# Filler matmuls on the Tensor engine through the last iteration of the token and attention pipeline

A Trainium2 kernel in raw Bass, reviewed for correctness before it was run.

## The reference

~~~python
import numpy as np
import jax
import jax.numpy as jnp
def _softmax(x, axis=-1):
    return jax.nn.softmax(x, axis=axis)
def _gelu(x):
    return jax.nn.gelu(x, approximate=True)
def _silu(x):
    return jax.nn.silu(x)
def _sigmoid(x):
    return jax.nn.sigmoid(x)
def _layernorm(x, axis=-1, eps=1e-05):
    m = jnp.mean(x, axis=axis, keepdims=True)
    v = jnp.var(x, axis=axis, keepdims=True)
    return (x - m) / jnp.sqrt(v + eps)
def _scatter_add(tgt, idx, src, axis=0):
    return tgt.at[idx].add(src)
def _segment_sum(src, seg, n):
    return jax.ops.segment_sum(src, seg, n)
kernel_name = 'mk_vit_tower_d1_tok_img512_r4_b47b0b'
def setup_inputs(seed: int=0):
    np.random.seed(seed)
    _w = jnp.asarray
    def _rec_inputs():
        import jax
        import jax.numpy as jnp
        _rk = jax.random.key(seed)
        x = -0.000147625 + 0.999875 * jax.random.normal(jax.random.fold_in(_rk, 1), (128, 3, 224, 224), jnp.float32)
        return x
    x = _rec_inputs()
    def _L0_tok_setup():
        import jax, jax.numpy as jnp
        import numpy as np
        N_PATCHES = 8
        PATCH = 28
        C = 3
        IN_D = C * PATCH * PATCH
        HID = 128
        SEQ = N_PATCHES * N_PATCHES + 1
        def _positional_embedding(seq_len, dim):
            i = np.arange(seq_len)[:, None].astype(np.float32)
            j = np.arange(dim)[None, :].astype(np.float32)
            ang = i / np.power(100000.0, j / dim)
            pe = np.where(j % 2 == 0, np.sin(ang), np.cos(ang))
            return jnp.asarray(pe, dtype=jnp.float32)
        key = jax.random.key(seed)
        k1, k2, k3, k4 = jax.random.split(key, 4)
        B = 64
        X = jax.random.normal(k1, (B, C, 224, 224), dtype=jnp.float32)
        bound = 1.0 / np.sqrt(IN_D)
        W = jax.random.uniform(k2, (HID, IN_D), minval=-bound, maxval=bound, dtype=jnp.float32)
        b = jax.random.uniform(k3, (HID,), minval=-bound, maxval=bound, dtype=jnp.float32)
        class_token = jax.random.uniform(k4, (1, HID), dtype=jnp.float32)
        pos_embed = _positional_embedding(SEQ, HID)
        return {'X': X, 'W': W, 'b': b, 'class_token': class_token, 'pos_embed': pos_embed}
    _L0_tok_all = _L0_tok_setup()
    _L0_tok_in = {k: v for k, v in _L0_tok_all.items() if k in ('W', 'b', 'class_token', 'pos_embed')}
    del _L0_tok_all
    def _L0_attn_setup():
        import jax, jax.numpy as jnp
        import numpy as np
        L, B = (512, 8)
        SIZE, NUM_HEADS, QK, V, MAXPOS = (128, 4, 128, 256, 512)
        LN_EPS = 1e-05
        def _multihead_damped_ema(x, p_raw, a_raw, beta, gamma, omega):
            length = x.shape[0]
            residual = x * omega
            xT = jnp.transpose(x, (1, 2, 0))
            p = jax.nn.sigmoid(p_raw)
            q = 1.0 - p * jax.nn.sigmoid(a_raw)
            vander = jnp.arange(length, dtype=x.dtype)[None, None, :] * jnp.log(q)
            kernel = p * beta * jnp.exp(vander)
            scaling = gamma.shape[1] ** (-0.5)
            k = jnp.einsum('dhl,dh->dl', kernel, gamma * scaling)
            n = 2 * length
            out = jnp.fft.irfft(jnp.fft.rfft(xT, n=n) * jnp.fft.rfft(k, n=n), n=n)[..., :length]
            return jax.nn.relu(jnp.transpose(out, (2, 0, 1)) + residual)
        def _simple_rel_pos_bias(w, length, max_positions):
            rel = jnp.arange(length)[None, :] - jnp.arange(length)[:, None]
            return w[max_positions - 1 + rel]
        key = jax.random.key(seed)
        ks = jax.random.split(key, 16)
        n = lambda k, sh, s=0.02: jax.random.normal(k, sh, dtype=jnp.float32) * s
        return {'x': jax.random.normal(ks[0], (L, B, SIZE), dtype=jnp.float32), 'proj_v_w': n(ks[1], (V, SIZE)), 'proj_v_b': jnp.zeros((V,), jnp.float32), 'proj_mx_w': n(ks[2], (QK + V + 2 * SIZE, SIZE)), 'proj_mx_b': jnp.zeros((QK + V + 2 * SIZE,), jnp.float32), 'proj_h_w': n(ks[3], (SIZE, V)), 'proj_h_b': jnp.zeros((SIZE,), jnp.float32), 'qk_weight': n(ks[4], (2, QK)), 'qk_bias': jnp.zeros((2, QK), jnp.float32), 'damping_factor': n(ks[5], (SIZE, NUM_HEADS, 1), 0.2), 'decay_factor': n(ks[6], (SIZE, NUM_HEADS, 1), 0.2), 'ema_expansion': n(ks[7], (SIZE, NUM_HEADS, 1), 1.0), 'ema_kernel_proj': n(ks[8], (SIZE, NUM_HEADS), 1.0), 'ema_residual_w': n(ks[9], (SIZE,), 1.0), 'rel_pos_bias_w': n(ks[10], (2 * MAXPOS - 1,)), 'ln_w': jnp.ones((SIZE,), jnp.float32), 'ln_b': jnp.zeros((SIZE,), jnp.float32)}
    _L0_attn_all = _L0_attn_setup()
    _L0_attn_in = {k: v for k, v in _L0_attn_all.items() if k in ('proj_v_w', 'proj_v_b', 'proj_mx_w', 'proj_mx_b', 'proj_h_w', 'proj_h_b', 'qk_weight', 'qk_bias', 'damping_factor', 'decay_factor', 'ema_expansion', 'ema_kernel_proj', 'ema_residual_w', 'rel_pos_bias_w', 'ln_w', 'ln_b')}
    del _L0_attn_all
    def _L0_ffn_setup():
        import jax, jax.numpy as jnp
        import numpy as np
        B, T, D = (4, 2048, 128)
        E, F, CAP = (8, 512, 1024)
        key = jax.random.key(seed)
        ks = jax.random.split(key, 6)
        s = 0.02
        return {'x': jax.random.normal(ks[0], (B, T, D), dtype=jnp.float32), 'Wr': jax.random.normal(ks[1], (D, E), dtype=jnp.float32) * s, 'W1': jax.random.normal(ks[2], (E, D, F), dtype=jnp.float32) * s, 'b1': jax.random.normal(ks[3], (E, F), dtype=jnp.float32) * s, 'W2': jax.random.normal(ks[4], (E, F, D), dtype=jnp.float32) * s, 'b2': jax.random.normal(ks[5], (E, D), dtype=jnp.float32) * s}
    _L0_ffn_all = _L0_ffn_setup()
    _L0_ffn_in = {k: v for k, v in _L0_ffn_all.items() if k in ('Wr', 'W1', 'b1', 'W2', 'b2')}
    del _L0_ffn_all
    return {'x': x, 'L0_tok_W': _L0_tok_in['W'], 'L0_tok_b': _L0_tok_in['b'], 'L0_tok_class_token': _L0_tok_in['class_token'], 'L0_tok_pos_embed': _L0_tok_in['pos_embed'], 'L0_attn_proj_v_w': _L0_attn_in['proj_v_w'], 'L0_attn_proj_v_b': _L0_attn_in['proj_v_b'], 'L0_attn_proj_mx_w': _L0_attn_in['proj_mx_w'], 'L0_attn_proj_mx_b': _L0_attn_in['proj_mx_b'], 'L0_attn_proj_h_w': _L0_attn_in['proj_h_w'], 'L0_attn_proj_h_b': _L0_attn_in['proj_h_b'], 'L0_attn_qk_weight': _L0_attn_in['qk_weight'], 'L0_attn_qk_bias': _L0_attn_in['qk_bias'], 'L0_attn_damping_factor': _L0_attn_in['damping_factor'], 'L0_attn_decay_factor': _L0_attn_in['decay_factor'], 'L0_attn_ema_expansion': _L0_attn_in['ema_expansion'], 'L0_attn_ema_kernel_proj': _L0_attn_in['ema_kernel_proj'], 'L0_attn_ema_residual_w': _L0_attn_in['ema_residual_w'], 'L0_attn_rel_pos_bias_w': _L0_attn_in['rel_pos_bias_w'], 'L0_attn_ln_w': _L0_attn_in['ln_w'], 'L0_attn_ln_b': _L0_attn_in['ln_b'], 'L0_ffn_Wr': _L0_ffn_in['Wr'], 'L0_ffn_W1': _L0_ffn_in['W1'], 'L0_ffn_b1': _L0_ffn_in['b1'], 'L0_ffn_W2': _L0_ffn_in['W2'], 'L0_ffn_b2': _L0_ffn_in['b2']}
def reference(x, L0_tok_W, L0_tok_b, L0_tok_class_token, L0_tok_pos_embed, L0_attn_proj_v_w, L0_attn_proj_v_b, L0_attn_proj_mx_w, L0_attn_proj_mx_b, L0_attn_proj_h_w, L0_attn_proj_h_b, L0_attn_qk_weight, L0_attn_qk_bias, L0_attn_damping_factor, L0_attn_decay_factor, L0_attn_ema_expansion, L0_attn_ema_kernel_proj, L0_attn_ema_residual_w, L0_attn_rel_pos_bias_w, L0_attn_ln_w, L0_attn_ln_b, L0_ffn_Wr, L0_ffn_W1, L0_ffn_b1, L0_ffn_W2, L0_ffn_b2):
    import jax
    import jax.numpy as jnp
    def _L0_tok_ref(X, W, b, class_token, pos_embed):
        import jax, jax.numpy as jnp
        import numpy as np
        N_PATCHES = 8
        PATCH = 28
        C = 3
        IN_D = C * PATCH * PATCH
        HID = 128
        SEQ = N_PATCHES * N_PATCHES + 1
        def _positional_embedding(seq_len, dim):
            i = np.arange(seq_len)[:, None].astype(np.float32)
            j = np.arange(dim)[None, :].astype(np.float32)
            ang = i / np.power(100000.0, j / dim)
            pe = np.where(j % 2 == 0, np.sin(ang), np.cos(ang))
            return jnp.asarray(pe, dtype=jnp.float32)
        B = X.shape[0]
        patches = X.reshape(B, C, N_PATCHES, PATCH, N_PATCHES, PATCH)
        patches = patches.transpose(0, 2, 4, 1, 3, 5).reshape(B, N_PATCHES * N_PATCHES, IN_D)
        tokens = jnp.einsum('bpi,hi->bph', patches, W) + b
        cls = jnp.broadcast_to(class_token[None, :, :], (B, 1, HID))
        tokens = jnp.concatenate([cls, tokens], axis=1)
        return tokens * pos_embed[None, :, :]
    def _L0_attn_ref(x, proj_v_w, proj_v_b, proj_mx_w, proj_mx_b, proj_h_w, proj_h_b, qk_weight, qk_bias, damping_factor, decay_factor, ema_expansion, ema_kernel_proj, ema_residual_w, rel_pos_bias_w, ln_w, ln_b):
        import jax, jax.numpy as jnp
        import numpy as np
        L, B = (512, 8)
        SIZE, NUM_HEADS, QK, V, MAXPOS = (128, 4, 128, 256, 512)
        LN_EPS = 1e-05
        def _multihead_damped_ema(x, p_raw, a_raw, beta, gamma, omega):
            length = x.shape[0]
            residual = x * omega
            xT = jnp.transpose(x, (1, 2, 0))
            p = jax.nn.sigmoid(p_raw)
            q = 1.0 - p * jax.nn.sigmoid(a_raw)
            vander = jnp.arange(length, dtype=x.dtype)[None, None, :] * jnp.log(q)
            kernel = p * beta * jnp.exp(vander)
            scaling = gamma.shape[1] ** (-0.5)
            k = jnp.einsum('dhl,dh->dl', kernel, gamma * scaling)
            n = 2 * length
            out = jnp.fft.irfft(jnp.fft.rfft(xT, n=n) * jnp.fft.rfft(k, n=n), n=n)[..., :length]
            return jax.nn.relu(jnp.transpose(out, (2, 0, 1)) + residual)
        def _simple_rel_pos_bias(w, length, max_positions):
            rel = jnp.arange(length)[None, :] - jnp.arange(length)[:, None]
            return w[max_positions - 1 + rel]
        length, batch, size = x.shape
        res_in = x
        value = jax.nn.relu(x @ proj_v_w.T + proj_v_b)
        ema_out = _multihead_damped_ema(x, damping_factor, decay_factor, ema_expansion, ema_kernel_proj, ema_residual_w)
        base = ema_out @ proj_mx_w.T + proj_mx_b
        residual_weight = jax.nn.sigmoid(base[..., :size])
        qk_gates = jax.nn.relu(base[..., size:size + QK + V])
        intermediate = base[..., size + QK + V:]
        qk = qk_gates[..., :QK]
        att_gate = qk_gates[..., QK:]
        qkp = qk[..., None, :] * qk_weight + qk_bias
        query = jnp.transpose(qkp[:, :, 0], (1, 0, 2))
        key_t = jnp.transpose(qkp[:, :, 1], (1, 0, 2))
        val_t = jnp.transpose(value, (1, 0, 2))
        bias = _simple_rel_pos_bias(rel_pos_bias_w, length, MAXPOS)
        scaling = QK ** (-0.5)
        scores = jnp.einsum('bld,bmd->blm', query * scaling, key_t) + bias
        attn = jax.nn.softmax(scores.astype(jnp.float32), axis=-1).astype(scores.dtype)
        wout = jnp.einsum('blm,bmv->blv', attn, val_t)
        wout = jnp.transpose(wout, (1, 0, 2))
        h = jax.nn.relu(intermediate + wout * att_gate @ proj_h_w.T + proj_h_b)
        out = res_in + residual_weight * (h - res_in)
        mu = out.mean(axis=-1, keepdims=True)
        var = ((out - mu) ** 2).mean(axis=-1, keepdims=True)
        out = (out - mu) * jax.lax.rsqrt(var + LN_EPS) * ln_w + ln_b
        return out
    def _L0_ffn_ref(x, Wr, W1, b1, W2, b2):
        import jax, jax.numpy as jnp
        import numpy as np
        B, T, D = (4, 2048, 128)
        E, F, CAP = (8, 512, 1024)
        Bb, Tt, Dd = x.shape
        N = Bb * Tt
        C = min(CAP, N)
        x_flat = x.reshape(N, Dd)
        logits = x_flat @ Wr
        probs = jax.nn.softmax(logits, axis=0)
        vals, idx = jax.lax.top_k(probs.T, C)
        selected = x_flat[idx]
        h = jax.nn.gelu(jnp.einsum('ecd,edf->ecf', selected, W1) + b1[:, None, :], approximate=False)
        out_e = jnp.einsum('ecf,efd->ecd', h, W2) + b2[:, None, :]
        weighted = vals[..., None] * out_e
        output = jnp.zeros_like(x_flat).at[idx.reshape(-1)].add(weighted.reshape(-1, Dd))
        return output.reshape(Bb, Tt, Dd)
    h = _L0_tok_ref(x, L0_tok_W, L0_tok_b, L0_tok_class_token, L0_tok_pos_embed)
    h = h + _L0_attn_ref(_layernorm(h, axis=-1), L0_attn_proj_v_w, L0_attn_proj_v_b, L0_attn_proj_mx_w, L0_attn_proj_mx_b, L0_attn_proj_h_w, L0_attn_proj_h_b, L0_attn_qk_weight, L0_attn_qk_bias, L0_attn_damping_factor, L0_attn_decay_factor, L0_attn_ema_expansion, L0_attn_ema_kernel_proj, L0_attn_ema_residual_w, L0_attn_rel_pos_bias_w, L0_attn_ln_w, L0_attn_ln_b)
    h = h + _L0_ffn_ref(_layernorm(h, axis=-1), L0_ffn_Wr, L0_ffn_W1, L0_ffn_b1, L0_ffn_W2, L0_ffn_b2)
    return h
_drawn_inputs = setup_inputs
def setup_inputs(seed=0):
    import zlib
    import numpy as np
    out = dict(_drawn_inputs(seed))
    spreads = {'L0_attn_proj_v_b': (0.0, 0.8),
     'L0_attn_proj_mx_b': (0.0, 0.1),
     'L0_attn_proj_h_b': (0.0, 0.1),
     'L0_attn_qk_bias': (0.0, 2.0),
     'L0_attn_ln_w': (1.0, 0.2),
     'L0_attn_ln_b': (0.0, 0.1)}
    factors = {'L0_attn_proj_v_w': 8.0,
     'L0_attn_proj_h_w': 8.0,
     'L0_attn_qk_weight': 64.0,
     'L0_attn_damping_factor': 8.0,
     'L0_attn_decay_factor': 8.0,
     'L0_attn_rel_pos_bias_w': 64.0,
     'L0_ffn_Wr': 64.0,
     'L0_ffn_W1': 64.0,
     'L0_ffn_b1': 64.0,
     'L0_ffn_W2': 64.0,
     'L0_ffn_b2': 64.0}
    for name, (base, spread) in spreads.items():
        noise = np.random.default_rng([zlib.crc32(name.encode()), seed]).standard_normal(out[name].shape)
        drawn = base * np.exp(spread * noise) if base else spread * noise
        out[name] = jnp.asarray(drawn.astype(out[name].dtype))
    for name, factor in factors.items():
        out[name] = (out[name] * factor).astype(out[name].dtype)
    return out
~~~

## The kernel before

This version passed the check below.

Parts that the change does not touch are left out, as marked.

~~~python
import concourse.bass as bass
from concourse import mybir
from contextlib import ExitStack
class Count:
    def __init__(self, sem, per=1):
        self.sem = sem
        self.per = per
    def done(self, n, k=None):
        return self.sem, n * self.per + (self.per if k is None else k)
def begun(n):
    return not isinstance(n, int) or n >= 0
class Group:
    def __init__(self, row, g, u, tiles, position, parity):
        self.row = row
        self.g = g
        self.u = u
        self.tiles = tiles
        self.position = position
        self.parity = parity
        self.cols = tiles * 128
def vit_tower(nc, x, tok_w, tok_b, cls_token, pos_embed, proj_v_w, proj_v_b, proj_mx_w, proj_mx_b,
              proj_h_w, proj_h_b, qk_weight, qk_bias, damping, decay, ema_expansion, ema_proj,
# ... lines 23 to 26 left out
    ALU = mybir.AluOpType
    ACT = mybir.ActivationFunctionType
    AX = mybir.AxisListType
    ds = bass.ds
    B, C, IMG, _ = x.shape
    SEQ, D = pos_embed.shape
    NP = 8
    PATCH = IMG // NP
    V = proj_v_w.shape[0]
    VC = V // 128
    QK = qk_weight.shape[1]
    HEADS = damping.shape[1]
    MAXPOS = (rel_pos_w.shape[0] + 1) // 2
    E, _, FF = w1.shape
    FC = FF // 128
    CAP = 1024
    NTOK = B * SEQ
    EPS = 1e-5
    QSCALE = QK ** -0.5
    EMA_SCALE = HEADS ** -0.5
    ROW = D + E
    SPLIT = 13
    BLOCKS = SEQ // SPLIT
    KEYS = E * SPLIT
    NKEY = BLOCKS * B
    PADS = SEQ + 1
    STEPS = 14
    ROWS = C * PATCH
    EXTRA = ROWS // 2
    KROWS = ROWS + EXTRA
    REST = 9
    PASSES = PATCH - REST
    HALF = B // 2
    NCOL = HALF * NP
    CHUNK = 16
    CHUNKS = B // CHUNK
    CCOL = CHUNK * NP
    RAWW = CHUNK * IMG
    PLANEW = PASSES * NCOL
    STAGEW = REST * 2 * CCOL
    RING = 3
    ctx = ExitStack()
    with ctx:
        def sb(name, shape, dt=F32):
            return ctx.enter_context(nc.sbuf_tensor(name, shape, dt))
        def count(name, per=1):
            return Count(ctx.enter_context(nc.semaphore(name)), per)
        XS = sb("XS", [128, 2 * PLANEW + STAGEW + RING * RAWW])
        flat = XS[:, :]
        PL = flat[:, 0:2 * PLANEW].rearrange("p (h n) -> p h n", h=2)
        AREA = REST * NCOL
        ST = flat[:, 2 * PLANEW:2 * PLANEW + STAGEW]\
            .rearrange("p (a m j r) -> p a m j r", a=2, j=REST, r=2)
        RAW = flat[:, 2 * PLANEW + STAGEW:2 * PLANEW + STAGEW + RING * RAWW].rearrange("p (a n) -> p a n", a=RING)
        WT = sb("WT", [128, PASSES, D])
        ident = sb("ident", [128, 128])
        VT = sb("VT", [128, 120])
        WvT = sb("WvT", [128, V])
# ... lines 85 to 97 left out
        LG = sb("LG", [128, SEQ, E])
        tokT = sb("tokT", [128, NP, B])
        H = sb("H", [128, 2, 4, D])
        X = sb("X", [128, 4, D])
        XT = sb("XT", [128, 2, 512])
        Vv = sb("Vv", [128, 4, V])
        Y = sb("Y", [128, 2, 512])
        ET = sb("ET", [128, 2, 512])
        QKT = sb("QKT", [128, 512])
        QT = sb("QT", [128, 512])
        GT = sb("GT", [128, VC, 512])
        TH = sb("TH", [128, 512])
        S = sb("S", [128, 4, 128])
        PT = QKT
        G = sb("G", [128, VC, 512])
        HR = QT
        OT = X[:, :, :].rearrange("p t n -> p (t n)")
        O = sb("O", [128, 4, D])
        XR = sb("XR", [128, 4, D])
# ... lines 117 to 128 left out
        WN = slab1[:, 0:C * PATCH * PATCH]
        WP = slab1[:, 2352:2352 + PASSES * 128].rearrange("p (t k) -> p t k", t=PASSES)
# ... lines 131 to 134 left out
        VN = slab1[:, at + 2 * V + 640:at + 2 * V + 640 + D]
        relN = slab1[:, at + 2 * V + 640 + D:at + 2 * V + 640 + 2 * D]
        flip = slab1[:, at + 2 * V + 640 + 2 * D:at + 2 * V + 640 + 3 * D]
        WQ = slab1[:, at + 2 * V + 640 + 3 * D:at + 2 * V + 640 + 3 * D + REST * 128].rearrange("p (j k) -> p j k", j=REST)
        assert at + 2 * V + 640 + 3 * D + REST * 128 <= PLANEW
        def rest_weight(j):
            return G[0:ROWS, j // 4, 128 * (j % 4):128 * (j % 4) + 128] if j < 8 else XR[0:ROWS, 0, :]
        R_TOKB, R_BV, R_BMX, R_BH, R_QKW, R_QKB, R_OMEGA, R_B1, R_B2, R_POS, R_CLS = \
            0, 1, 3, 8, 9, 11, 13, 14, 46, 54, 119
        def vcol(n):
            return VT[:, n:n + 1]
        def area(rows, half, a, m0=0, m1=NCOL // 2):
            if a < 2:
                v = PL[rows, half, AREA * a:AREA * a + AREA].rearrange("p (m j r) -> p m j r", j=REST, r=2)
            else:
                v = PL[rows, half, 2 * AREA:PLANEW].rearrange("p (m j r) -> p m j r", j=1, r=2)
            return v[:, m0:m1]
        spot = [0]
        def view(cols, dt=F32):
            a = spot[0]
            words = cols if dt != BF16 else (cols + 1) // 2
            spot[0] += words
            v = flat[:, a:a + words]
            return v if dt == F32 else v.bitcast(dt)
        W1s = view(2 * FF).rearrange("p (a f) -> p a f", a=2)
        W2s = view(2 * FF).rearrange("p (a c d) -> p a c d", a=2, c=FC)
        OW = flat[:, spot[0]:spot[0] + 2 * 8 * D].rearrange("p (a k d) -> p a k d", a=2, k=8)
        HT = flat[:, spot[0] + 2 * 8 * D:spot[0] + 2 * 8 * D + 2 * FC * 512]            .rearrange("p (a f n) -> p a f n", a=2, f=FC)
# ... lines 163 to 186 left out
        MB = view(E)
        mpick = view(E)
        mkey = view(1)
        DB = view(E * SEQ).rearrange("p (e s) -> p e s", e=E)
        EX = view(E * SEQ).rearrange("p (e s) -> p e s", e=E)
        PR = view(E * SEQ).rearrange("p (s e) -> p s e", e=E)
        sums = view(E)
        IS = view(E)
        spare = spot[0]
        LT = view(E * SEQ).rearrange("p (e s) -> p e s", e=E)
        EQ = view(E * SEQ).rearrange("p (e s) -> p e s", e=E)
        CL = view(E * SEQ).rearrange("p (e s) -> p e s", e=E)
        CQ = view(E * SEQ).rearrange("p (e s) -> p e s", e=E)
# ... lines 200 to 203 left out
        HI = view(E * PADS, BF16).rearrange("p (e s) -> p e s", e=E)
        LO = view(E * PADS, BF16).rearrange("p (e s) -> p e s", e=E)
# ... lines 206 to 213 left out
        IX = view(32)
        IDX = view(E * 8, I32).rearrange("p (e k) -> p e k", e=E)
        XG = [view(8 * ROW).rearrange("p (k r) -> p k r", k=8) for _ in range(2)]
        XG.append(flat[:, spare:spare + 8 * ROW].rearrange("p (k r) -> p k r", k=8))
        XGT = view(2 * 512).rearrange("p (a n) -> p a n", a=2)
        YT = view(2 * 512).rearrange("p (a n) -> p a n", a=2)
# ... lines 220 to 225 left out
        bank = [ctx.enter_context(nc.psum_tensor(f"bank{n}", [128, 512], F32)) for n in range(8)]
        TOK = [bank[0], bank[1]]
        TB0, TB1 = bank[2], bank[3]
        VB = [bank[4], bank[5]]
        DB0, DB1 = bank[6], bank[7]
        rows_d = nc.dram_tensor("token_rows", [NTOK, ROW], F32, kind="Internal").ap()
# ... lines 232 to 295 left out
        def unit(it):
            return 5.0 ** (6 - it % 7) * (1.0 if it < 7 else 2.0 ** -16)
        PARTS = ((0, 2), (2, E))
        CLS = Group(0, 0, None, 1, 0, 0)
        LAST = 2 * NP
        def first(gr):
            return isinstance(gr.g, int) and gr.g == 1
        def final(gr):
            return isinstance(gr.g, int) and gr.g == LAST
        def group(row, u):
            g = 2 * row + 1 + u
            return Group(row, g, u, 4, 4 * g - 3, 1 - u)
        SLOT = ["C 0 3", "w 0", "T a", "U b", "C 0 0", "Z b", "P b", "N a", "K 0", "X a", "E a", "C 0 1", "C 0 2",
                "W 0", "O b", "C 1 3", "w 1", "C 1 0", "A a", "H b", "C 1 1", "C 1 2", "W 1", "V a", "C 2 3", "w 2",
                "J b", "L b", "C 2 0", "C 2 1", "C 2 2", "W 2", "c a", "Y b", "C 3 3", "w 3", "d a", "F a", "M b",
                "D a", "I a", "C 3 0", "C 3 1", "C 3 2", "W 3", "v a", "Q b", "K 1", "S a", "R b"]
        AHEAD = 3
        DIRECT = range(3, CHUNKS)
        def passes_of(n):
            return PATCH if n in DIRECT else PASSES
        def passes_till(n):
            return sum(passes_of(m) for m in range(n))
        def shifted(n):
            return len([m for m in range(n % 2, n, 2) if m not in DIRECT])
        def chunk_of(i, u, place):
            if i == 0:
                return AHEAD + 4 * u + place if 4 * u + place <= CHUNKS - AHEAD else CHUNKS * NP
            return CHUNKS * i + 4 * u + 1 + place
        def slot(i, u, a, b, tokens):
            keep = []
            for entry in SLOT:
                s, *w = entry.split()
                if s == "K":
                    if tokens and u == 1:
                        keep.append((s, (int(w[0]), i)))
                elif s in "CWw":
                    n = chunk_of(i, u, int(w[0]))
                    if tokens and n < CHUNKS * NP:
                        keep.append((s, (n, *(int(v) for v in w[1:]))))
                else:
                    gr = a if w[0] == "a" else b
                    if gr:
                        keep.append((s, (gr,)))
            return keep
        block = ctx.enter_context(nc.Block())
        def run(eng, stages, tokens_at=None, last=True):
            def iteration(i, slots, tokens):
                for u, (a, b) in enumerate(slots):
                    for s, w in slot(i, u, a, b, tokens):
                        if s in stages:
                            stages[s](*w)
                        if tokens_at and tokens and s not in "KCWw":
                            tokens_at(s, i, a, u)
                    if tokens_at and tokens:
                        tokens_at("end", i, a, u)
            def pair(i):
                return (group(i - 1, 0), group(i - 2, 1)), (group(i - 1, 1), group(i - 1, 0))
            iteration(0, ((CLS, None), (None, None)), True)
            iteration(1, ((group(0, 0), CLS), (group(0, 1), group(0, 0))), True)
            for i in range(2, NP):
                iteration(i, pair(i), True)
            if last:
                iteration(NP, pair(NP), False)
                iteration(NP, ((None, group(NP - 1, 1)),), False)
        @block.sync
        def _(sp):
            def rows_of(k, hy, c):
                return x[CHUNK * k:CHUNK * k + CHUNK, c, ds(hy * PATCH, PATCH), :].rearrange("b p w -> p b w")
            def raw(n, c):
                return RAW[c:ROWS:C, n % RING, :].rearrange("p (b w) -> p b w", b=CHUNK)
            def load_chunk(n):
                if n < CHUNKS * NP:
                    for c in range(C):
                        sp.dma_start(raw(n, c), rows_of(n % CHUNKS, n // CHUNKS, c)).then_inc(load[n % RING].sem, 16)
            def stage_W(n):
                sp.wait_ge(*copied.done(n))
                sp.wait_ge(*staged.done(n))
                sp.sem_inc(passed_sp.sem, 1)
                load_chunk(n + RING)
            load_chunk(0)
            sp.dma_start(WN, tok_w).then_inc(w_loaded.sem, 16)
            for n in range(1, RING):
                load_chunk(n)
            for n in range(AHEAD):
                stage_W(n)
            def stage_M(gr):
                sp.wait_ge(*dve_M.done(gr.g, 3))
                sp.dma_start(out[:, ds(gr.position, gr.tiles), :], O[:, 0:gr.tiles, :]).then_inc(out_stored.sem, 16)
            def stage_R(gr):
                sp.wait_ge(*dve_Q.done(gr.g))
                sp.sem_inc(passed_sp.sem, 1)
                sp.dma_start(rows_v[:, ds(gr.position, gr.tiles), 0:D], XR[:, 0:gr.tiles, :]).then_inc(row_stored.sem, 16)
            run(sp, {"W": stage_W, "M": stage_M, "R": stage_R}, last=False)
            def load_experts(h, e):
                sp.dma_start(W1s[:, h, :], w1[ds(e, 1), :, :].rearrange("e d f -> d (e f)")).then_inc(w_in[h].sem, 16)
                sp.dma_start(W2s[:, h, :, :], w2[ds(e, 1), :, :].rearrange("e (c f) d -> f (e c) d", f=128))\
                    .then_inc(w_in[h].sem, 16)
            sp.wait_ge(*pe_tok.done(CHUNKS * NP - 1))
            for h in range(2):
                load_experts(h, h)
            for gr in (group(NP - 2, 1), group(NP - 1, 0), group(NP - 1, 1)):
                stage_M(gr)
                stage_R(gr)
# ... lines 399 to 407 left out
        def _(pool):
            pool.memset(ident[:, :], 0.0)
            pool.memset(flip, 0.0)
            pool.memset(neghalf[:, :], -0.5).then_inc(pool_c.sem, 1)
            pool.wait_ge(*pool_c.done(0))
            pool.affine_select(out=ident[:, :], in_=ident[:, :], compare_op=ALU.not_equal, fill=1.0, base=0,
                               pattern=[[-1, 128]], channel_multiplier=1)
            pool.affine_select(out=flip, in_=flip, compare_op=ALU.not_equal, fill=1.0, base=-127,
# ... lines 416 to 430 left out
            def later_constants():
                pool.wait_ge(*pe_tok.done(CHUNKS * NP - 1))
                pool.memset(ones, 1.0)
                pool.memset(low, 1.0)
# ... lines 435 to 440 left out
                pool.memset(begin[:, 1, 2:4], -0.5 * 2.0 ** -16)
                pool.iota(digit, pattern=[[1, 4]], base=1, channel_multiplier=0, allow_small_or_imprecise_dtypes=True)
                pool.iota(io32, pattern=[[0, PADS // 2], [1, 32], [0, 2]], base=0, channel_multiplier=0,
                          allow_small_or_imprecise_dtypes=True)
                pool.iota(ioP, pattern=[[1, PADS]], base=0, channel_multiplier=0, allow_small_or_imprecise_dtypes=True)
                pool.iota(iob, pattern=[[0, 1]], base=0, channel_multiplier=1, allow_small_or_imprecise_dtypes=True)\
                    .then_inc(pool_c.sem, 1)
                pool.wait_ge(*pool_c.done(1))
# ... lines 449 to 475 left out
            def stage_C(n, piece):
# ... lines 477 to 480 left out
                if begun(n - 2):
                    if n - 2 in DIRECT:
                        pool.wait_ge(*pe_tok.done(n - 2))
                    else:
                        pool.wait_ge(*extras[n % 2].done(shifted(n - 2)))
                    pool.sem_inc(passed.sem, 1)
# ... lines 487 to 526 left out
            def scatter(e, half):
                if e and half == 0:
                    pool.wait_ge(*scattered.done(e - 1))
                pool.wait_ge(*dve_ow.done(2 * e + half))
# ... lines 531 to 550 left out
        def _(act):
# ... lines 552 to 554 left out
            for v, row, n in vectors:
                src = v.rearrange("(a n) -> a n", n=128) if len(v.shape) == 1 else \
                    v.rearrange("a (k n) -> (a k) n", n=128)
                act.dma_start(VN[row:row + n, :], src).then_inc(v_loaded.sem, 16)
# ... lines 559 to 588 left out
            def evacuate(n, dst, src):
                act.wait_ge(*pe_pro.done(n))
                act.activation(dst, src, ACT.Copy).then_inc(pro_evac.sem, 1)
            wt = WT[:, :, :].rearrange("p t k -> p (t k)")
            first_copy(0)
            evacuate(0, VT[:, :], bank[5][:, 0:120])
# ... lines 595 to 702 left out
            def below(it, j):
                keys = key if it < 7 else key2
                return act.activation(seen[0:KEYS, j, :], keys[0:KEYS, :], ACT.Sign, bias=cand[0:KEYS, j:j + 1],
                                      scale=-1.0, accum_out=cnt[0:KEYS, j:j + 1])
# ... lines 707 to 738 left out
        def _(dve):
# ... lines 740 to 810 left out
            def stage_V(gr):
                if begun(gr.g - 1):
                    dve.wait_ge(*pe_O.done(gr.g - 1))
                for k in range(2):
                    dve.wait_ge(*pe_V.done(gr.g, k + 1))
                    if gr.tiles == 1:
                        c = slice(128 * k, 128 * k + 128)
                        ins = dve.tensor_tensor(Vv[:, 0, c], VB[k][:, 0:128], nbv[:, c], ALU.max)
                    else:
                        ins = dve.tensor_tensor(Vv[:, 2 * k:2 * k + 2, :],
                                                VB[k][:, :].rearrange("p (t v) -> p t v", v=V),
# ... lines 822 to 848 left out
            def stage_S(gr):
# ... lines 850 to 857 left out
                if begun(gr.g - 2):
                    dve.wait_ge(*act_S.done(gr.g - 2))
                dve.tensor_reduce(nmax[:, p, 0:n], S[:, 0:n, :], AX.X, ALU.max, negate=True)\
                    .then_inc(dve_S.sem, 1)
            def stage_Z(gr):
# ... lines 863 to 879 left out
            def stage_J(gr):
                n, p = gr.cols, gr.parity
                if gr.g == LAST - 1:
                    dve.wait_ge(*pe_tok.done(CHUNKS * NP - 1))
                    dve.tensor_reduce(pick, ident[:, 0:KEYS].rearrange("p (c e) -> p e c", e=E), AX.X, ALU.add)\
                        .then_inc(picked.sem, 1)
                dve.wait_ge(*pool_H.done(gr.g))
# ... lines 887 to 889 left out
                dve.wait_ge(*dve_H.done(gr.g, 1))
                dve.wait_ge(*pe_X.done(gr.g if final(gr) else gr.g + 1))
                dve.scalar_tensor_tensor(out=OT[:, 0:n], in0=HR[:, 0:n], scalar=0.5, in1=XT[:, p, 0:n],
                                         op0=ALU.mult, op1=ALU.add).then_inc(dve_H.sem, 1)
            def stage_Y(gr):
                dve.wait_ge(*act_L.done(gr.g))
                if begun(gr.g - 2):
                    dve.wait_ge(*pool_L.done(gr.g - 2))
                dve.wait_ge(*dve_T.done(gr.g if final(gr) else gr.g + 1))
                statistics(lambda t: O[:, t, :], mvB, dve_L, gr, 1)
            def stage_M(gr):
# ... lines 901 to 926 left out
            EARLY = SEQ - 4
# ... lines 928 to 949 left out
            J, BEG = digit[0:KEYS, :], begin[0:KEYS, :, :]
            CA, AW, BS, TM = cand[0:KEYS, :], away[0:KEYS, :], base[0:KEYS, :], times[0:KEYS, :]
# ... lines 952 to 954 left out
            for it in range(STEPS):
# ... lines 956 to 959 left out
                dve.wait_ge(*cand_ready.done(it))
                keys = key if it < 7 else key2
                for j in range(2):
                    last = dve.tensor_scalar(seen[0:KEYS, j, :], keys[0:KEYS, :], CA[:, j:j + 1], 0.0, ALU.is_lt, ALU.add,
                                             accum_out=cnt[0:KEYS, j:j + 1])
                last.then_inc(cnt_d.sem, 1)
                if k == 0:
                    dve.tensor_copy(AW, BEG[:, it // 7, :]).then_inc(away_ready.sem, 1)
                else:
                    digits(AW, TM4, AW, it - 1).then_inc(away_ready.sem, 1)
                dve.wait_ge(*away_ready.done(it))
# ... lines 971 to 1006 left out
            CB = bank[2][:, 256:256 + E]
# ... lines 1008 to 1104 left out
            for n in range(1, 2 * E):
                e, half = divmod(n, 2)
                if n > 1:
                    result(n - 1, 1 - half, (n - 1) // 2)
                if half and e + 3 < E:
                    token_index(e + 3)
                if not half and e + 2 < E:
                    index_lists(e + 2)
                if n > 1:
                    weigh(n - 1, 1 - half, (n - 1) // 2 % 2, (n - 1) // 2)
                if half and e + 1 < E:
                    values(e + 1)
                if half and e + 4 < E:
                    one_hots(e + 4)
            result(2 * E - 1, 1, E - 1)
            weigh(2 * E - 1, 1, 1, E - 1)
        @block.tensor
        def _(pe):
            pe.wait_ge(*const_ready.done(0))
            pe.wait_ge(*v_loaded.done(0))
            pe.wait_ge(*m_loaded.done(0))
            pe.transpose(bank[5][:, 0:120], VN[0:120, :], ident[0:120, 0:120])
            for k in range(VC):
                last = pe.transpose(bank[5][:, 128 + 128 * k:256 + 128 * k], WvN[:, k, :], ident[:, :])
            last.then_inc(pe_pro.sem, 1)
            for k in range(4):
                last = pe.transpose(bank[6][:, 128 * k:128 * k + 128], WmN[:, k, :], ident[:, :])
            last.then_inc(pe_pro.sem, 1)
            pe.transpose(bank[7][:, 0:128], WmN[:, 4, :], ident[:, :])
            for k in range(VC):
                last = pe.transpose(bank[7][:, 128 + 128 * k:256 + 128 * k], WhN[:, 128 * k:128 * k + 128], ident[:, :])
            last.then_inc(pe_pro.sem, 1)
            pe.wait_ge(*wp_ready.done(0))
            for n in range(4):
                for k in range(4):
                    last = pe.transpose(bank[n][0:KROWS, 128 * k:128 * k + 128], WP[:, 4 * n + k, 0:KROWS], ident[:, :])
                last.then_inc(pe_pro.sem, 1)
            for k in range(2):
                pe.transpose(bank[4][0:KROWS, 128 * k:128 * k + 128], WP[:, 16 + k, 0:KROWS], ident[:, :])
            pe.transpose(bank[4][0:ROWS, 256:384], WP[:, 18, 0:ROWS], ident[:, :]).then_inc(pe_pro.sem, 1)
            pe.wait_ge(*c_loaded.done(0))
            pe.wait_ge(*pro_evac.done(4))
            pe.matmul(bank[7][:, 384:512], flip, relN, start=True, stop=True).then_inc(pe_pro.sem, 1)
            pe.wait_ge(*pro_evac.done(2))
            pe.wait_ge(*wq_ready.done(0))
            for h, (b, j0, j1, c0) in enumerate(((5, 0, 4, 0), (6, 4, 8, 0), (2, 8, 9, 0))):
                if b == 2:
                    pe.wait_ge(*pro_evac.done(7))
                for j in range(j0, j1):
                    last = pe.transpose(bank[b][0:ROWS, c0 + 128 * (j - j0):c0 + 128 * (j - j0) + 128], WQ[:, j, 0:ROWS], ident[:, :])
                last.then_inc(pe_pro.sem, 1)
            pe.wait_ge(*pro_evac.done(11))
            pe.wait_ge(*consts_done.done(0))
            STREAM = [(n, t) for n in range(CHUNKS * NP) for t in range(passes_of(n))]
            def token_pass(p):
                n, t = STREAM[p]
                i, k = divmod(n, CHUNKS)
                half, m0, c0 = k // 4, CCOL // 2 * (k % 4), CCOL * (k % 4)
                if t == 0:
                    pe.wait_ge(*copied.done(n))
                    if n in DIRECT:
                        pe.wait_ge(*staged.done(n))
                    else:
                        pe.wait_ge(*extras[n % 2].done(shifted(n)))
                    if k % 4 == 0 and begun(i - 1):
                        pe.wait_ge(*dve_K[half].done(i - 1))
                rows = slice(0, KROWS if t < 2 * REST and n not in DIRECT else ROWS)
                if t < PASSES:
                    weights, pixels = WT[rows, t, :], area(rows, half, t // REST, m0, m0 + CCOL // 2)[:, :, t % REST, :]
                else:
                    weights, pixels = rest_weight(t - PASSES), ST[rows, n % 2, :, t - PASSES, :]
                ins = pe.matmul(TOK[half][:, c0:c0 + CCOL], weights, pixels, start=(t == 0), stop=(t == passes_of(n) - 1))
                if t == passes_of(n) - 1:
                    ins.then_inc(pe_tok.sem, 1)
            FILL = {"T": 15, "P": 4, "V": 15, "L": 21, "D": 4, "I": 17}
            FILL_CLS = {"T": 2, "X": 3, "V": 4, "D": 5, "I": 6}
            place = [0]
            def tokens_until(n, end):
                while n and place[0] < end:
                    token_pass(place[0])
                    place[0] += 1
                    n -= 1
            def tokens_after(s, i, a, u):
                end = passes_till(CHUNKS * i + 4 * u + (4 if i or u else 6))
                if a is CLS and s in FILL_CLS:
                    tokens_until(end, passes_till(FILL_CLS[s]))
                elif s == "end":
                    tokens_until(end, end)
                elif a is not CLS:
                    tokens_until(FILL.get(s, 0), end)
            tokens_until(PASSES, PASSES)
            pe.wait_ge(*pro_evac.done(14))
            def tile(t, gr, n):
                return t[:, 128 * n:128 * n + 128]
            def stage_T(gr):
                if first(gr):
                    pe.wait_ge(*act_T.done(0))
                elif begun(gr.g - 2):
                    pe.wait_ge(*act_Q.done(gr.g - 2))
                if gr.u == 0:
                    for half in range(2):
                        pe.wait_ge(*dve_K[half].done(gr.row))
                for t in range(gr.tiles):
                    last = pe.transpose(tile(TB0, gr, t), tokT[:, (gr.u or 0) * 4 + t, :], ident[:, :])
                last.then_inc(pe_T.sem, 1)
            def stage_X(gr):
                pe.wait_ge(*dve_N.done(gr.g))
                if first(gr):
                    pe.wait_ge(*act_X.done(0))
                elif begun(gr.g - 2):
                    pe.wait_ge(*act_R.done(gr.g - 2))
                for t in range(gr.tiles):
                    last = pe.transpose(tile(TB1, gr, t), X[:, t, :], ident[:, :])
                last.then_inc(pe_X.sem, 1)
            def stage_V(gr):
                pe.wait_ge(*act_X.done(gr.g))
                xt = XT[:, gr.parity, :]
                for k in range(2):
                    if begun(gr.g - 1):
                        pe.wait_ge(*dve_O.done(gr.g - 1, k + 1))
                    if gr.tiles == 1:
                        last = pe.matmul(VB[k][:, 0:128], xt[:, 0:128], WvT[:, 128 * k:128 * k + 128],
                                         start=True, stop=True)
                    else:
                        for t in range(2):
                            a = 128 * (2 * k + t)
                            last = pe.matmul(VB[k][:, V * t:V * t + V], xt[:, a:a + 128], WvT[:, :],
                                             start=True, stop=True)
                    last.then_inc(pe_V.sem, 1)
            def stage_D(gr):
# ... lines 1235 to 1237 left out
                if begun(gr.g - 1):
                    pe.wait_ge(*dve_S.done(gr.g - 1, 1))
                pe.matmul(DB0[:, 0:n], WmT[:, 1, :], et, start=True, stop=True).then_inc(pe_D.sem, 1)
                if begun(gr.g - 1):
                    pe.wait_ge(*act_H.done(gr.g - 1))
                pe.matmul(DB1[:, 0:n], WmT[:, 2, :], et, start=True, stop=True).then_inc(pe_D.sem, 1)
            def stage_I(gr):
                n = gr.cols
                et = ET[:, gr.parity, 0:n]
                pe.wait_ge(*act_D.done(gr.g, 1))
                pe.matmul(DB0[:, 0:n], WmT[:, 3, :], et, start=True, stop=True).then_inc(pe_D.sem, 1)
                pe.wait_ge(*act_D.done(gr.g, 2))
                pe.matmul(DB1[:, 0:n], WmT[:, 0, :], et, start=True, stop=True).then_inc(pe_D.sem, 1)
            def stage_S(gr):
                pe.wait_ge(*act_A.done(gr.g))
                pe.wait_ge(*act_D.done(gr.g, 3))
                for t in range(gr.tiles):
                    last = pe.matmul(tile(DB0, gr, t), tile(QT, gr, t), tile(QKT, gr, t), start=True, stop=True)
                last.then_inc(pe_S.sem, 1)
            def stage_P(gr):
                pe.wait_ge(*dve_Z.done(gr.g))
                pe.wait_ge(*(act_Q.done(gr.g - 1) if final(gr) else act_T.done(gr.g + 1)))
                for t in range(gr.tiles):
                    last = pe.transpose(tile(TB0, gr, t), S[:, t, :], ident[:, :])
                last.then_inc(pe_P.sem, 1)
            def stage_O(gr):
                pe.wait_ge(*act_P.done(gr.g))
                for c in range(VC):
                    pe.wait_ge(*dve_V.done(gr.g))
                    for t in range(gr.tiles):
                        last = pe.matmul(tile(VB[c], gr, t), Vv[:, t, 128 * c:128 * c + 128],
                                         tile(PT, gr, t), start=True, stop=True)
                    last.then_inc(pe_O.sem, 1)
            def stage_H(gr):
                n = gr.cols
                pe.wait_ge(*act_D.done(gr.g, 4))
                pe.matmul(DB1[:, 0:n], WmT[:, 4, :], ET[:, gr.parity, 0:n], start=True, stop=False)
                for c in range(VC):
                    pe.wait_ge(*dve_O.done(gr.g, c + 1))
                    last = pe.matmul(DB1[:, 0:n], WhT[:, c, :], G[:, c, 0:n], start=False, stop=(c == VC - 1))
                last.then_inc(pe_H.sem, 1)
            def stage_L(gr):
                pe.wait_ge(*dve_H.done(gr.g))
                pe.wait_ge(*(act_R.done(gr.g - 1) if final(gr) else act_X.done(gr.g + 1)))
                for t in range(gr.tiles):
                    last = pe.transpose(tile(TB1, gr, t), tile(OT, gr, t), ident[:, :])
                last.then_inc(pe_L.sem, 1)
            def stage_Q(gr):
                pe.wait_ge(*dve_Q.done(gr.g))
                pe.wait_ge(*act_P.done(gr.g))
                for t in range(gr.tiles):
                    last = pe.transpose(tile(TB0, gr, t), XR[:, t, 0:D], ident[:, :])
                last.then_inc(pe_Q.sem, 1)
            def stage_R(gr):
                pe.wait_ge(*act_Q.done(gr.g))
                pe.wait_ge(*act_L.done(gr.g))
                for t in range(gr.tiles):
                    last = pe.matmul(TB1[:, E * t:E * t + E], X2T[:, t, :], Wr[:, :], start=True, stop=True)
                last.then_inc(pe_R.sem, 1)
                if gr.g == LAST - 1:
                    pe.wait_ge(*dve_K[0].done(NP - 1))
                    pe.wait_ge(*act_R.done(LAST - 3))
                    for j in range(BLOCKS - 1):
                        last = pe.transpose(bank[0][0:KEYS, 128 * j:128 * j + 128],
                                            LG[:, SPLIT * j:SPLIT * j + SPLIT, :].rearrange("p s e -> p (s e)"), ident[:, :])
                    last.then_inc(keys_T.sem, 1)
            run(pe, {"T": stage_T, "X": stage_X, "V": stage_V, "D": stage_D, "I": stage_I, "S": stage_S, "P": stage_P,
                     "O": stage_O, "H": stage_H, "L": stage_L, "Q": stage_Q, "R": stage_R}, tokens_after)
            pe.wait_ge(*max_part.done(0))
            pe.transpose(bank[2][0:E, 0:128], mpart, ident[:, :]).then_inc(max_T.sem, 1)
            pe.wait_ge(*dve_K[1].done(NP - 1))
            pe.wait_ge(*act_R.done(LAST))
            pe.transpose(bank[1][0:KEYS, 0:128], LG[:, SPLIT * (BLOCKS - 1):SEQ, :].rearrange("p s e -> p (s e)"), ident[:, :]).then_inc(keys_T.sem, 1)
            pe.wait_ge(*max_all.done(0))
            pe.transpose(bank[2][:, 128:128 + E], mall[0:E, :].to_broadcast([E, 128]), ident[0:E, 0:E])\
                .then_inc(max_B.sem, 1)
            pe.wait_ge(*pool_f.done(0))
            for it in range(STEPS):
                pe.wait_ge(*cnt_d.done(it))
                pe.wait_ge(*cnt_a.done(it))
                pe.matmul(bank[3][0:KEYS, 0:4], blk, cnt, start=True, stop=True).then_inc(cnt_summed.sem, 1)
                if it == 8:
                    pe.wait_ge(*w_in[0].done(0))
                if 8 <= it < STEPS - 1:
                    pe.matmul(bank[6][:, :], ident[:, :], W1s[:, 0, :], start=True, stop=True)
                if it == 3:
                    pe.wait_ge(*sums_ready.done(0))
                    pe.matmul(bank[4][:, 0:E], ones, sums, start=True, stop=True).then_inc(sums_B.sem, 1)
            pe.wait_ge(*cut_ready.done(0))
            pe.transpose(bank[2][:, 256:256 + KEYS], cut[0:KEYS, :].bitcast(F32).to_broadcast([KEYS, 128]),
                         ident[0:KEYS, 0:KEYS]).then_inc(cut_B.sem, 1)
            def offsets(part):
                a, b = PARTS[part]
                off = bank[4 + 3 * part]
                pe.wait_ge(*scanned.done(part))
                pe.matmul(off[:, 16 + a:16 + b], low, CL[:, a:b, SEQ - 1], start=True, stop=True)
                pe.matmul(off[:, 32 + a:32 + b], low, CQ[:, a:b, SEQ - 1], start=True, stop=False)
                pe.matmul(off[:, 32 + a:32 + b], ones, CL[:, a:b, SEQ - 1], start=False, stop=True)\
                    .then_inc(offset.sem, 1)
            def compact(e):
# ... lines 1338 to 1350 left out
            def rows_in(n, half, e):
# ... lines 1352 to 1354 left out
                for k in range(4):
                    last = pe.transpose(bank[1][:, 128 * k:128 * k + 128], XG[e % 3][:, 4 * half + k, 0:D], ident[:, :])
                last.then_inc(pe_gt.sem, 1)
            def hidden(n, half, h, j):
                pe.wait_ge(*w_in[h].done(j))
                pe.wait_ge(*act_gt.done(n))
                for f in range(FC):
                    if begun(n - 1):
                        pe.wait_ge(*act_hid.done(n - 1, f + 1))
                    pe.matmul(bank[3 + f][:, :], W1s[:, h, 128 * f:128 * f + 128], XGT[:, half, :],
                              start=True, stop=True).then_inc(pe_hid.sem, 1)
            def result(n, half, h):
                if n:
                    pe.wait_ge(*dve_y.done(n - 1))
                else:
                    pe.wait_ge(*slots.done(1))
                for f in range(FC):
# ... lines 1372 to 1375 left out
            def rows_out(n, half):
# ... lines 1377 to 1379 left out
                for k in range(4):
                    last = pe.transpose(bank[2][:, 128 * k:128 * k + 128], YT[:, half, 128 * k:128 * k + 128],
                                        ident[:, :])
                last.then_inc(pe_yt.sem, 1)
            def warm(n):
                for _ in range(n):
                    pe.matmul(bank[6][:, :], ident[:, :], W1s[:, 0, :], start=True, stop=True)
            offsets(0)
            warm(5)
# ... lines 1389 to 1401 left out
            for n in range(1, 2 * E):
# ... lines 1403 to 1406 left out
                if n + 1 < 2 * E:
                    rows_in(n + 1, 1 - half, (n + 1) // 2)
                if half and e + 3 < E:
                    compact(e + 3)
                if not half and e + 2 < E:
                    spread_lists(e + 2)
                if n > 1:
# ... lines 1414 to 1416 left out
_INS = ['x', 'L0_tok_W', 'L0_tok_b', 'L0_tok_class_token', 'L0_tok_pos_embed', 'L0_attn_proj_v_w',
# ... lines 1418 to 1422 left out
def kernel(**inputs):
# ... lines 1424 to 1428 left out
    for name in _INS:
        a = np.ascontiguousarray(inputs[name])
        arrays[f"in_{name}"] = a
        args.append(nc.dram_tensor(f"in_{name}", a.shape, mybir.dt.from_np(a.dtype), kind="ExternalInput").ap())
    shape = (inputs['x'].shape[0],) + tuple(inputs['L0_tok_pos_embed'].shape)
    out = nc.dram_tensor("out_0", shape, mybir.dt.float32, kind="ExternalOutput").ap()
# ... lines 1435 to 1438 left out
~~~

## The change

In the last iteration there are no token passes left to issue, so the Tensor engine idles between the attention stages of the final groups and its clock can fall back. The change calls the `tokens_at` hook in that iteration too and issues a tuned number of short matmuls after chosen stages. Their product goes to the second token bank, which is free by then and which nobody reads before it is rewritten. The existing `warm` matmuls do the same job in the expert phase.

~~~diff
--- before.py
+++ after.py
@@ -343,11 +343,11 @@
                 for u, (a, b) in enumerate(slots):
                     for s, w in slot(i, u, a, b, tokens):
                         if s in stages:
                             stages[s](*w)
-                        if tokens_at and tokens and s not in "KCWw":
+                        if tokens_at and s not in "KCWw":
                             tokens_at(s, i, a, u)
-                    if tokens_at and tokens:
+                    if tokens_at:
                         tokens_at("end", i, a, u)
             def pair(i):
                 return (group(i - 1, 0), group(i - 2, 1)), (group(i - 1, 1), group(i - 1, 0))
             iteration(0, ((CLS, None), (None, None)), True)
@@ -1183,9 +1183,15 @@
                 while n and place[0] < end:
                     token_pass(place[0])
                     place[0] += 1
                     n -= 1
+            UNREAD = {"T": 12, "P": 3, "V": 8, "L": 18, "I": 4}
+            UNREAD_LAST = {"P": 3, "H": 12, "L": 36}
             def tokens_after(s, i, a, u):
+                if i == NP:
+                    for _ in range((UNREAD if a else UNREAD_LAST).get(s, 0)):
+                        pe.matmul(TOK[1][:, 0:128], WT[:, 0, :], ident[:, :], start=True, stop=True)
+                    return
                 end = passes_till(CHUNKS * i + 4 * u + (4 if i or u else 6))
                 if a is CLS and s in FILL_CLS:
                     tokens_until(end, passes_till(FILL_CLS[s]))
                 elif s == "end":
~~~

## The check

The check is the build for the chip, then a run in the instruction-level simulator with its race detector on. The run must end, and the outputs must be finite and agree with the reference within bounds. The ways it can end:

A. it passes
B. a data race: two accesses to the same memory (SBUF, PSUM or DRAM) that nothing orders, a PSUM bank conflict among them
C. a semaphore race: a wait that different increments can meet, or an increment or clear that is not ordered with a wait and can change what the wait sees
D. deadlock or hang: instructions wait on each other for ever, whether the build finds the cycle, the simulator stops, or the run times out
E. NaN or inf turns up in an output or on the way
F. wrong values: finite, but they differ from the reference by more than the check allows
G. a read of memory that was never written or still holds another tile's data, or an access out of bounds
H. the build refuses the kernel: no space, an operand or instruction that the hardware rules do not allow, or a check of the builder such as low-precision accumulation
I. the chip stops the program with an error

## The review, before the run

**Control flow.** Dropping `and tokens` changes only the two `iteration(NP, ...)` calls, since every other iteration passes True. There `tokens_after` returns before `tokens_until`, so no token pass is issued again. `slot` still drops K, C, W and w. In the first call `a` is a Group and `UNREAD` applies: 12 + 3 + 8 + 18 + 4 = 45 matmuls per slot, 90 over two slots. In the second call `a` is None and `UNREAD_LAST` gives 51. The visible `run(sp, ...)` passes no hook. Calls from other engines are only partly visible.

**Bank 1, earlier reader.** `TOK[1]` was last read by the Vector engine in K 1 of row 7. The first filler follows `stage_T` of `group(7, 0)`. That stage has `u == 0` and runs `pe.wait_ge(*dve_K[half].done(gr.row))` for both halves with row 7. The read is finished before the first filler. Safe.

**Bank 1, later writer and reader.** The next write is `pe.transpose(bank[1][0:KEYS, 0:128], ...)`, on the same engine in program order. It covers the 104 × 128 region that later carries keys, and its reader follows `keys_T`. The early key transposes in `stage_R` (`gr.g == LAST - 1`) go to bank 0, which the fillers avoid. Every filler has `start=True, stop=True`, and no accumulation group is open in bank 1. Safe.

**Semaphores and deadlock.** The fillers wait on nothing and increment nothing. No count moves and no cycle can form.

**Operand legality.** Stationary [128, 128], moving [128, 128], fp32 output of 128 columns: within one bank. Both operands start at partition 0.

**WT, ordering.** ScalarE fills WT in the prologue, and the Tensor engine passes `pro_evac.done(14)` before the stages. In the lines shown, the later-phase views are carved from `flat`, which is XS, not WT. If a hidden line reuses WT once `pe_tok` is complete, the fillers would race with it; nothing visible does.

**WT, contents.** This is the place that deserves the least trust. `ROWS = C * PATCH` = 84, `EXTRA` = 42, `KROWS` = 126. The prologue builds the weights with `pe.transpose(bank[n][0:KROWS, ...], WP[:, 4 * n + k, 0:KROWS], ident[:, :])`, so only partitions 0 to 125 of the source banks are produced. The evacuation lines are partly hidden, but the source has no defined rows 126 and 127 to copy.

Every older reader respects this: `rows = slice(0, KROWS if ... else ROWS)`, then `WT[rows, t, :]`. The new line reads `WT[:, 0, :]`, all 128 partitions. Partitions 126 and 127 of WT have no visible writer; only a hidden write to them would help.

The simulator fills never-written memory with NaN. The filler contracts over the partitions, so each output element includes WT[126, m] · ident[126, n] and the same term for 127. NaN times zero is NaN, so two rows poison the whole 128 × 128 product, not just two columns. The existing `warm` matmuls avoid this: ident and W1s are filled on all 128 partitions and W1s is waited for.

Bank 1 is overwritten before any use, so the final output would stay right. The fault shows only if the simulator objects to a NaN in an instruction's operand or result. Such a check would stop at the first filler, after stage T of `group(7, 0)`. It could be reported as a NaN on the way or as a read of unwritten memory. Limiting both operands to `0:KROWS` would remove the doubt.

**Numerics.** No real value changes; wrong finite values are very unlikely.

Chances: A 24%, B 6%, C 1%, D 1%, E 40%, F 1%, G 25%, H 1%, I 1%.

Forecast: E

## The result

The version read memory that it had not written, or went out of bounds.

~~~text
RuntimeError: Attempt to read data for sbuf tensor WT (id: 7) accessed memory that's partially uninitialized
~~~

## The repair

A later version passed the same check. Against the failing version:

~~~diff
--- before.py
+++ after.py
@@ -1183,19 +1183,19 @@
                 while n and place[0] < end:
                     token_pass(place[0])
                     place[0] += 1
                     n -= 1
             UNREAD = {"T": 12, "P": 3, "V": 8, "L": 18, "I": 4}
             UNREAD_LAST = {"P": 3, "H": 12, "L": 36}
             def tokens_after(s, i, a, u):
                 if i == NP:
                     for _ in range((UNREAD if a else UNREAD_LAST).get(s, 0)):
-                        pe.matmul(TOK[1][:, 0:128], WT[:, 0, :], ident[:, :], start=True, stop=True)
+                        pe.matmul(TOK[1][:, 0:128], WT[0:KROWS, 0, :], ident[0:KROWS, :], start=True, stop=True)
                     return
                 end = passes_till(CHUNKS * i + 4 * u + (4 if i or u else 6))
                 if a is CLS and s in FILL_CLS:
                     tokens_until(end, passes_till(FILL_CLS[s]))
                 elif s == "end":
                     tokens_until(end, end)
                 elif a is not CLS:
                     tokens_until(FILL.get(s, 0), end)
             tokens_until(PASSES, PASSES)
~~~

## Why

The fault is the stationary operand of the new filler:

`pe.matmul(TOK[1][:, 0:128], WT[:, 0, :], ident[:, :], start=True, stop=True)`

`WT` is declared as `sb("WT", [128, PASSES, D])`, so `WT[:, 0, :]` names all 128 partitions of pass 0. The kernel does not fill that many. `PATCH` is 224 / 8 = 28, `ROWS` is 3 · 28 = 84, `EXTRA` is 42, and `KROWS` is 126.

The prologue transposes produce the pass-0 weights as `bank[n][0:KROWS, 128 * k:128 * k + 128]` from `WP[:, 4 * n + k, 0:KROWS]`. No visible line gives `WT` contents for partitions 126 and 127.

In the lines shown, the passing version did not ask for them. `token_pass` sets `rows = slice(0, KROWS if t < 2 * REST and n not in DIRECT else ROWS)` and reads `WT[rows, t, :]`.

**Order of events.** Dropping `tokens` from the two conditions in `run` lets the hook be called in `iteration(NP, ...)`. In its first slot `a` is `group(7, 0)`. The first entry of `SLOT` with a Tensor stage and a group in that iteration is `"T a"`, so `stage_T` runs, then the hook with `s == "T"`, which issues 12 fillers. In the lines shown, the first of these is the first read of `WT` past row 125.

The message names the tensor and says "partially uninitialized", which fits 126 written partitions out of 128. It gives no instruction and no partition.

**What the repair does.** It changes one line, to `WT[0:KROWS, 0, :], ident[0:KROWS, :]`. The `WT` slice removes the read of the unwritten rows. The `ident` slice keeps the two contraction extents equal. `ident` itself was not at fault: `pool.memset(ident[:, :], 0.0)` fills all of it.

The repaired version passes while reading rows 0 to 125 of pass 0. The unwritten bytes in the failing read therefore lay in partition 126, partition 127 or both.

This is a cure and not a way round the check. The kernel no longer reads undefined bytes, and the filler still loads 128 weight columns, streams 128 moving columns and writes the same region of bank 1.

**What has nothing to do with it.** The repair leaves these as they were, and the check passes with them:

- the dropped `tokens` conditions, apart from making the fillers run at all;
- the counts in `UNREAD` and `UNREAD_LAST`;
- the choice of `TOK[1]`;
- the early `return`, which keeps `tokens_until` out of this iteration.

**Not settled.** The evacuation lines that copy into `WT` are left out, so whether both rows or only one were unwritten is not shown. Whether the fillers shorten the run is not shown either.

## On a chip

No harm is visible in the code: the filler's product is waited on by nobody, and the later `pe.transpose(bank[1][0:KEYS, 0:128], ...)` writes 104 partitions of the same columns anew. No visible line sets the two rows, so on a chip the product would be meaningless but, as far as the visible code shows, unused. This rests on the visible code, some readers of bank 1 being left out; it was not run on a chip.

## The review in hindsight

The review found the cause. It counted `KROWS` = 126, set `WT[:, 0, :]` against `WT[rows, t, :]`, said that partitions 126 and 127 have no visible writer, and proposed the limit to `0:KROWS` that the repair uses. It then chose E over G, 40 to 25.

The step that went wrong is "The fault shows only if the simulator objects to a NaN in an instruction's operand or result." It made an objection to a NaN the condition for any report. It did add that the stop could be reported as a read of unwritten memory, but it did not put the two events in order. The read of `WT` comes before any product exists, so a check on the read stops first.

The review's own findings pointed the same way. No visible line reads the product, so the visible code gave a NaN no way to an output, while the filler plainly read rows that no visible line had written. A defect that is itself a plain matmul's read of unwritten SBUF memory belongs under G, and E needed the simulator to let that read through first. The sentence about NaN poisoning the whole product is plausible arithmetic, but no run reached it.

## What to carry to other kernels

When a change adds a read of an existing buffer, even in a dummy instruction whose result is thrown away, compare its slice with the rows that the writers fill and with the slices that the older readers use. A full `:` on the partition dimension is suspect wherever the other readers pass an explicit limit. When a matmul operand is cut along its partitions, cut the other to the same extent. If the defect is a read of unwritten bytes, weigh first that the check may stop at that read, as it did here, before any value is computed from it.
